# A change to a kernel

A Trainium2 kernel in Tile. Each change is traced through the code before it is run; then its result is given, and at the end why.

## The inputs

From the reference program:

~~~python
kernel_name = 'mk_conv_preact_d1_conv_nchw128_9bf02f'
def setup_inputs(seed: int = 0):
    np.random.seed(seed)
    _w = jnp.asarray
    def _rec_inputs():
        import jax
        import jax.numpy as jnp
        _gk = jax.random.key(seed)
        x = -0.000296 + 1 * jax.random.normal(jax.random.fold_in(_gk, 1), (160, 128, 32, 32), jnp.float32)
        return x
    x = _rec_inputs()
    def _L0_conv_setup():
        import jax, jax.numpy as jnp
        import numpy as np
        N = 5
        IN_CH = 128
        OUT_CH = 128
        K = 3
        STRIDE = 1
        PAD = 1
        RES_DENOS = (3.0, 5.0)
        def _ste_floor(v):
            return v + jax.lax.stop_gradient(jnp.floor(v) - v)
        key = jax.random.key(seed)
        kx, ku = jax.random.split(key)
        D = IN_CH * OUT_CH * K * K
        x = jax.random.normal(kx, (160, IN_CH, 32, 32), dtype=jnp.float32)
        U = jax.random.normal(ku, (N, D), dtype=jnp.float32) * jnp.sqrt(2.0 / D).astype(jnp.float32)
        return {'x': x, 'U': U}
    _L0_conv_all = _L0_conv_setup()
    _L0_conv_in = {k: v for k, v in _L0_conv_all.items() if k in ('U', )}
    del _L0_conv_all
    return {
        "x": x,
        "L0_conv_U": _L0_conv_in["U"],
    }
~~~

## The kernel

This version passes the check below.

~~~python
from contextlib import ExitStack
import concourse.bass as bass
import concourse.tile as tile
from concourse import mybir
from concourse._compat import with_exitstack
from concourse.masks import make_identity
F32 = mybir.dt.float32
I32 = mybir.dt.int32
MM = mybir.dt.float16
ALU = mybir.AluOpType
ACTF = mybir.ActivationFunctionType
AX = mybir.AxisListType
PSUM = bass.MemoryType.PSUM
N_SETS = 5
GROUP = 4
TAPS = 9
ROW = 3
EPS = 1e-5
NB = 2
LAST = 4
LIFT = 2.0**14
LEAST, MOST = 2.0**-10, 0.04
WIDEST = 40.0
class Steps:
    def __init__(self, nc, pool):
        self.nc = nc
        self.pool = pool
        self.s1, self.s2, self.lift = (self.col(tag) for tag in ("s1", "s2", "lift"))
        self.parts1, self.parts2 = (
            tuple(self.col(tag + part) for part in ("r", "n", "nhi", "nlo"))
            for tag in ("s1", "s2")
        )
        self.far = self.col("fari", I32)
    def col(self, tag, dt=F32):
        return self.pool.tile([self.nc.NUM_PARTITIONS, 1], dt, tag=tag, name=tag)
    def from_range(self, extg):
        nc, col = self.nc, self.col
        def divide_exact(tag, q1, a, m):
            q0, rem = col(tag + "q0"), col(tag + "rem")
            yield nc.vector.tensor_scalar_mul(q0, a, 1.0 / m)
            yield nc.vector.scalar_tensor_tensor(rem, q0, -(m - 1.0), a, ALU.mult, ALU.add)
            yield nc.vector.tensor_sub(rem, rem, q0)
            yield nc.vector.scalar_tensor_tensor(q1, rem, 1.0 / m, q0, ALU.mult, ALU.add)
        def parts(out, s):
            r, neg, hi, lo = out
            yield nc.vector.tensor_scalar_mul(neg, s, -1.0)
            yield nc.vector.reciprocal(r, s)
            yield nc.vector.tensor_single_scalar(
                hi.bitcast(I32), neg.bitcast(I32), -4096, op=ALU.bitwise_and
            )
            yield nc.vector.tensor_sub(lo, neg, hi)
        span = col("span")
        yield nc.vector.tensor_reduce(span, extg, AX.X, ALU.add)
        yield from divide_exact("s1", self.s1, span, 3.0)
        yield from parts(self.parts1, self.s1)
        yield from divide_exact("s2", self.s2, self.s1, 5.0)
        yield nc.vector.tensor_scalar_mul(self.lift, self.s2, LIFT)
        yield from parts(self.parts2, self.s2)
        self.span, self.big = span, col("big")
        yield nc.vector.tensor_reduce(self.big, extg, AX.X, ALU.max)
    def choose(self):
        nc, far = self.nc, self.col("far")
        nc.vector.scalar_tensor_tensor(
            far, self.span, WIDEST, self.big, ALU.mult, ALU.is_lt
        )
        for limit, op in ((MOST, ALU.is_gt), (LEAST, ALU.is_lt)):
            nc.vector.scalar_tensor_tensor(far, self.s2, limit, far, op, ALU.max)
        nc.vector.tensor_copy(self.far, far)
    def nearest(self, pool, v, parts, name, dt, by_scalar=False):
        tag = "ns" if by_scalar else "nn"
        n = pool.tile(list(v.shape), dt, tag=tag, name=f"{tag}_{name}")
        engine = self.nc.scalar.mul if by_scalar else self.nc.vector.tensor_scalar_mul
        engine(n, v, parts[0])
        return n
    def floor_div(self, k, v, n, t, below, parts):
        nc = self.nc
        r, _, hi, lo = parts
        yield nc.vector.scalar_tensor_tensor(t, n, hi, v, ALU.mult, ALU.add)
        yield nc.vector.scalar_tensor_tensor(t, n, lo, t, ALU.mult, ALU.add)
        yield nc.vector.scalar_tensor_tensor(t, t, r, n, ALU.mult, ALU.add)
        yield nc.vector.tensor_tensor(below, t, n, ALU.is_lt)
        yield nc.vector.tensor_sub(k, n, below)
    def quantise(self, pool, un, name, dt, by_scalar=False):
        ints = mybir.dt.int16 if dt == MM else I32
        yield (nn := self.nearest(pool, un, self.parts1, name, ints, by_scalar))
        tt, k1, k2, rest = (
            pool.tile(list(un.shape), kind, tag=tag, name=f"{tag}_{name}")
            for tag, kind in (("tt", F32), ("k1", dt), ("k2", dt), ("rest", F32))
        )
        below = pool.tile(list(un.shape), MM, tag="lt", name=f"lt_{name}") if dt == MM else tt
        yield from self.floor_div(k1, un, nn, tt, below, self.parts1)
        yield self.nc.vector.scalar_tensor_tensor(
            rest, k1, self.parts1[1], un, ALU.mult, ALU.add
        )
        yield (nn := self.nearest(pool, rest, self.parts2, name + "_2", ints))
        yield from self.floor_div(k2, rest, nn, tt, below, self.parts2)
        return k1, k2
def run(steps):
    while True:
        try:
            next(steps)
        except StopIteration as end:
            return end.value
def group_mean_matrix(nc, pool):
    P = nc.NUM_PARTITIONS
    gavg = pool.tile([P, P // GROUP, GROUP], F32, tag="gavg", name="gavg")
    nc.gpsimd.memset(gavg, 1.0 / GROUP)
    nc.gpsimd.affine_select(
        out=gavg, in_=gavg, compare_op=ALU.is_ge, fill=0.0, base=0,
        pattern=[[-GROUP, P // GROUP], [0, GROUP]], channel_multiplier=1,
    )
    nc.gpsimd.affine_select(
        out=gavg, in_=gavg, compare_op=ALU.is_ge, fill=0.0, base=GROUP - 1,
        pattern=[[GROUP, P // GROUP], [0, GROUP]], channel_multiplier=-1,
    )
    return gavg.rearrange("p g k -> p (g k)")
class Statistics:
    size = 1024
    def __init__(self, nc, small, psum, gavg, mhalf, nb, scale, name):
        self.nc, self.small, self.psum, self.gavg, self.mhalf = nc, small, psum, gavg, mhalf
        self.nb, self.scale, self.name = nb, scale, name
        self.mv = self.tile("mv", [nb, 2])
    def tile(self, tag, shape):
        return self.small.tile(
            [self.nc.NUM_PARTITIONS, *shape], F32, tag=tag, name=f"{tag}{self.name}"
        )
    def image(self, j, image):
        half = image.shape[1] // 2
        st = self.small.tile(
            [self.nc.NUM_PARTITIONS, 2, 6], F32, tag="st", name=f"st{self.name}_{j}"
        )
        for h in range(2):
            self.nc.vector.bn_stats(st[:, h, :], image[:, h * half : (h + 1) * half])
        both = self.tile("both", [2])
        self.nc.vector.bn_aggr(both, st)
        self.nc.vector.tensor_scalar_mul(self.mv[:, j, 0:1], both[:, 0:1], -1.0)
        self.nc.vector.tensor_scalar_mul(
            self.mv[:, j, 1:2], both[:, 1:2], float(image.shape[1])
        )
    def image_sum(self, j, image, junk):
        self.nc.scalar.activation(
            junk, image, ACTF.Copy, scale=-1.0 / image.shape[1],
            accum_out=self.mv[:, j, 0:1],
        )
    def image_square(self, j, image, junk):
        self.nc.scalar.activation(
            junk, image, ACTF.Square, bias=self.mv[:, j, 0:1],
            accum_out=self.mv[:, j, 1:2],
        )
    def means(self):
        self.pg = self.psum.tile(
            [self.nc.NUM_PARTITIONS, 2, self.nb], F32, tag="pg", name=f"pg{self.name}"
        )
        self.nc.tensor.matmul(
            self.pg[:, 0, :], self.gavg, self.mv[:, :, 0], start=True, stop=True
        )
    def deviations(self):
        nc, mv = self.nc, self.mv
        self.ngm = self.tile("ngm", [self.nb])
        nc.scalar.copy(self.ngm, self.pg[:, 0, :])
        self.dv = self.tile("dv", [self.nb])
        nc.gpsimd.tensor_tensor(self.dv, mv[:, :, 0], self.ngm, ALU.subtract)
        nc.gpsimd.tensor_scalar_mul(self.dv, self.dv, self.size**0.5)
        nc.gpsimd.tensor_tensor(self.dv, self.dv, self.dv, ALU.mult)
        nc.gpsimd.tensor_tensor(self.dv, self.dv, mv[:, :, 1], ALU.add)
    def variances(self):
        self.nc.tensor.matmul(self.pg[:, 1, :], self.gavg, self.dv, start=True, stop=True)
    def deviation(self):
        nc = self.nc
        ve = self.tile("ve", [self.nb])
        nc.scalar.activation(
            ve, self.pg[:, 1, :], ACTF.Copy, scale=1.0 / self.size, bias=EPS
        )
        self.rstd = self.tile("rstd", [self.nb])
        nc.gpsimd.tensor_tensor(self.rstd, ve, self.mhalf[:, : self.nb], ALU.pow)
    def scales(self):
        nc = self.nc
        nc.gpsimd.tensor_scalar_mul(self.rstd, self.rstd, self.scale)
        self.shift = self.tile("shift", [self.nb])
        nc.gpsimd.tensor_tensor(self.shift, self.ngm, self.rstd, ALU.mult)
        self.twice = self.tile("twice", [self.nb])
        nc.gpsimd.tensor_scalar_mul(self.twice, self.ngm, 2.0)
def general_path(tc, keep, steps, x, u, out):
    nc = tc.nc
    IMGS, C, H, W = x.shape
    P = nc.NUM_PARTITIONS
    xv = x.rearrange("(b n) c h w -> n c b (h w)", n=N_SETS)
    ov = out.rearrange("(b n) c h w -> n c b (h w)", n=N_SETS)
    uv = u.rearrange("n (o i k) -> n o i k", o=C, k=TAPS)
    far = nc.values_load(steps.far[0:1, 0:1], min_val=0, max_val=1)
    with tc.If(far > 0), ExitStack() as ctx:
        one = ctx.enter_context(tc.tile_pool(name="g_one", bufs=1))
        psum = ctx.enter_context(tc.tile_pool(name="g_psum", bufs=1, space=PSUM))
        ident = one.tile([P, P], F32, tag="ident", name="g_ident")
        make_identity(nc, ident)
        gavg = group_mean_matrix(nc, one)
        mhalf = one.tile([P, 1], F32, tag="mhalf", name="g_mhalf")
        nc.gpsimd.memset(mhalf, -0.5)
        pad = one.tile([P, H + 2, W + 2], F32, tag="pad", name="g_pad")
        nc.gpsimd.memset(pad, 0.0)
        for n in range(N_SETS):
            un = one.tile([P, C, TAPS], F32, tag="u", name=f"g_u{n}")
            nc.sync.dma_start(un, uv[n])
            wn = one.tile([P, C, TAPS], F32, tag="w", name=f"g_w{n}")
            k1, k2 = run(steps.quantise(one, un, f"g{n}", F32))
            nc.vector.tensor_scalar_mul(wn, k1, steps.s1)
            nc.vector.scalar_tensor_tensor(wn, k2, steps.s2, wn, ALU.mult, ALU.add)
            wt = one.tile([P, TAPS, C], F32, tag="wt", name=f"g_wt{n}")
            for k in range(TAPS):
                pt = psum.tile([P, C], F32, tag="pt", name=f"g_pt{n}_{k}")
                nc.tensor.transpose(pt, wn[:, :, k], ident)
                nc.scalar.copy(wt[:, k, :], pt)
            with tc.For_i(0, IMGS // N_SETS, 1) as b:
                xt = one.tile([P, H * W], F32, tag="xt", name=f"g_xt{n}")
                nc.sync.dma_start(xt, xv[n, :, bass.ds(b, 1), :])
                stats = Statistics(nc, one, psum, gavg, mhalf, 1, 1.0, f"g{n}")
                stats.image(0, xt)
                stats.means()
                stats.deviations()
                stats.variances()
                stats.deviation()
                stats.scales()
                nc.vector.tensor_scalar(
                    pad[:, 1 : H + 1, 1 : W + 1],
                    xt.rearrange("p (h w) -> p h w", w=W),
                    stats.ngm, stats.rstd, ALU.add, ALU.mult,
                )
                pc = psum.tile([P, 2, H * W // 2], F32, tag="pc", name=f"g_pc{n}")
                for tap in range(TAPS):
                    kh, kw = divmod(tap, 3)
                    for h in range(2):
                        r0 = h * (H // 2) + kh
                        nc.tensor.matmul(
                            pc[:, h, :].rearrange("p (h w) -> p h w", w=W),
                            wt[:, tap, :],
                            pad[:, r0 : r0 + H // 2, kw : kw + W],
                            start=(tap == 0),
                            stop=(tap == TAPS - 1),
                        )
                xh = xt.rearrange("p (h f) -> p h f", h=2)
                nc.vector.tensor_add(xh, xh, pc)
                nc.sync.dma_start(ov[n, :, bass.ds(b, 1), :], xt)
class Main:
    STAT_LEAD = 14
    LOAD_LEAD = 20
    STEADY = 7
    BY_VECTOR = (8, 10, 11, 14, 19, 24, 29, 34)
    EARLY = 8
    FIRST = 3
    COLS = (1, 0, 2)
    G, SUM, DIFF, MINUS_G2 = slice(0, 3), 3, 4, 5
    def __init__(self, tc, ctx, keep, x, u, out):
        nc = self.nc = tc.nc
        self.imgs, C, self.H, self.W = x.shape
        P = self.P = nc.NUM_PARTITIONS
        assert C == P and self.H * self.W == 1024
        self.per_set = self.imgs // N_SETS
        self.xv = x.rearrange("(b n) c h w -> n c b (h w)", n=N_SETS)
        self.ov = out.rearrange("(b n) c h w -> n c b (h w)", n=N_SETS)
        self.uv = u.rearrange("n (o i k) -> n o i k", o=C, k=TAPS)
        def pool(name, bufs, **kw):
            return ctx.enter_context(tc.tile_pool(name=name, bufs=bufs, **kw))
        self.const = pool("const", 1)
        self.qpool = pool("quant", 1)
        self.wpool = pool("weights", 2)
        self.upool = pool("u", 1)
        self.xpool = pool("x", 12)
        self.zpool = pool("z", 3)
        self.parts = pool("parts", 5)
        self.rows = pool("rows", 4)
        self.wide = pool("wide", 1)
        self.wide_parts = pool("wide_parts", 2)
        self.evac = pool("evac", 2)
        self.sums = pool("sums", 4)
        self.unread = pool("unread", 1)
        self.small = pool("small", 3)
        self.ps_eo = pool("ps_eo", 2, space=PSUM)
        self.ps_m = pool("ps_m", 1, space=PSUM)
        self.ps_stat = pool("ps_stat", 1, space=PSUM)
        self.ps_tr = pool("ps_tr", 1, space=PSUM)
        self.steps = Steps(nc, keep)
        self.chunks, self.z, self.hi, self.v, self.eo, self.m = {}, {}, {}, {}, {}, {}
        self.sum = {}
        self.wts = {}
        self.columns = []
        cuts = [0, 2, 4, 8, 12, 16, 20, *range(24, self.imgs + 1, 8)]
        self.groups = [range(a, b) for a, b in zip(cuts, cuts[1:])]
        self.group_of = {i: k for k, g in enumerate(self.groups) for i in g}
        self.stats = {}
    def place(self, i):
        return divmod(i, self.per_set)
    def space(self, name):
        return self.xpool.tile([self.P, NB, 1024], F32, tag="xt", name=name)
    def load_set(self, n):
        self.us[n] = self.upool.tile([self.P, self.P, TAPS], F32, tag="u", name=f"u{n}")
        self.nc.sync.dma_start(self.us[n], self.uv[n])
    def load(self, c, single=False):
        xt = self.space(f"xt{c}")
        self.chunks[c] = xt
        n, b = self.place(c * NB)
        if not single:
            self.nc.sync.dma_start(xt, self.xv[n, :, b : b + NB, :])
            return
        for j in range(NB):
            self.nc.sync.dma_start(xt[:, j, :], self.xv[n, :, b + j, :])
    def image(self, i):
        return self.chunks[i // NB][:, i % NB, :]
    def weight_range(self, us):
        nc, P = self.nc, self.P
        pieces = [us[0][:, : P // 2], us[0][:, P // 2 :], *us[1:]]
        ext = self.const.tile([P, 2, len(pieces)], F32, tag="ext", name="ext")
        for k, piece in enumerate(pieces):
            nc.vector.tensor_reduce(ext[:, 0, k : k + 1], piece, AX.XY, ALU.max)
            nc.vector.tensor_reduce(
                ext[:, 1, k : k + 1], piece, AX.XY, ALU.min, negate=True
            )
        ext1 = self.const.tile([P, 2], F32, tag="ext1", name="ext1")
        nc.vector.tensor_reduce(ext1, ext, AX.X, ALU.max)
        return ext1
    def over_partitions(self, ext1, ident):
        nc, P = self.nc, self.P
        rows = self.ps_tr.tile([1, 2, P], F32, tag="pt", name="rows")
        for k in range(2):
            nc.tensor.transpose(rows[:, k, :], ext1[:, k : k + 1], ident)
        top = self.const.tile([1, 2], F32, tag="top", name="top")
        nc.vector.tensor_reduce(top, rows, AX.X, ALU.max)
        spread = self.ps_tr.tile([P, 2], F32, tag="pt", name="spread")
        nc.tensor.matmul(spread, self.ones, top, start=True, stop=True)
        return spread
    def make_column(self, n, col, by_scalar=False):
        nc, P = self.nc, self.P
        un = self.us[n].rearrange("o i (r c) -> o i r c", c=ROW)[:, :, :, col]
        k1, k2 = yield from self.steps.quantise(self.qpool, un, f"{n}_{col}", MM, by_scalar)
        if n == 0:
            parts = ((k1, self.ident5), (k2, self.ident))
            self.keep_column(n, col, self.turn_column(n, col, parts))
        else:
            m = self.qpool.tile([P, P, ROW], MM, tag="m", name=f"m{n}_{col}")
            nc.vector.scalar_tensor_tensor(m, k1, 5.0, k2, ALU.mult, ALU.add)
            self.columns.append((n, col, ((m, self.ident),)))
            yield
    def turn_column(self, n, col, parts):
        nc, P = self.nc, self.P
        pt = self.ps_tr.tile([P, ROW, P], F32, tag="pt", name=f"pt{n}_{col}")
        for k in range(ROW):
            for j, (part, diagonal) in enumerate(parts):
                nc.tensor.matmul(
                    pt[:, k, :], part[:, :, k], diagonal,
                    start=(j == 0), stop=(j == len(parts) - 1),
                )
        return pt
    def keep_column(self, n, col, pt):
        nc, P = self.nc, self.P
        wt = self.wpool.tile([P, 6, P], MM, tag=f"wt{col}", name=f"wt{n}_{col}")
        half = self.qpool.tile([P, ROW, P], MM, tag="half", name=f"half{n}_{col}")
        outer = self.qpool.tile([P, P], MM, tag="outer", name=f"outer{n}_{col}")
        nc.scalar.mul(wt[:, self.G, :], pt, 2.0 / LIFT)
        nc.scalar.mul(half, pt, 1.0 / LIFT)
        nc.gpsimd.tensor_tensor(outer, half[:, 0, :], half[:, 2, :], ALU.add)
        nc.gpsimd.tensor_tensor(wt[:, self.SUM, :], outer, half[:, 1, :], ALU.add)
        nc.gpsimd.tensor_tensor(wt[:, self.DIFF, :], outer, half[:, 1, :], ALU.subtract)
        nc.gpsimd.tensor_scalar_mul(wt[:, self.MINUS_G2, :], wt[:, 2, :], -1.0)
        self.wts[n, col] = wt
    def by_vector(self, i):
        return i in self.BY_VECTOR
    def measure(self, i, stages=(0, 1)):
        k = self.group_of[i]
        g = self.groups[k]
        if k not in self.stats:
            self.stats[k] = Statistics(
                self.nc, self.small, self.ps_stat, self.gavg, self.mhalf, len(g),
                self.steps.lift, k,
            )
        st, j, image = self.stats[k], i - g.start, self.image(i)
        if self.by_vector(i):
            st.image(j, image)
            return
        for s in stages:
            junk = self.unread.tile([self.P, 1024], MM, tag="junk", name=f"junk{i}_{s}")
            (st.image_sum, st.image_square)[s](j, image, junk)
    def normalise(self, i):
        nc = self.nc
        st = self.stats[self.group_of[i]]
        j = i - self.groups[self.group_of[i]].start
        z = self.zpool.tile([self.P, 1024], F32, tag="z", name=f"z{i}")
        nc.scalar.activation(
            z, self.image(i), ACTF.Identity,
            bias=st.shift[:, j : j + 1], scale=st.rstd[:, j : j + 1],
        )
        self.z[i] = z
    def high_part(self, i):
        hi = self.parts.tile([self.P, self.H, self.W], MM, tag="hi", name=f"hi{i}")
        self.nc.scalar.copy(hi.rearrange("p h w -> p (h w)"), self.z[i])
        self.hi[i] = hi
    def combined(self, i):
        return self.STEADY <= i < self.imgs and i % 2 == 1
    def column_of(self, i):
        k = self.group_of[i]
        j = i - self.groups[k].start
        return self.stats[k], slice(j, j + 1)
    def outer_rows(self, i):
        nc, P, H, W = self.nc, self.P, self.H, self.W
        st, j = self.column_of(i)
        v = self.v[i] = self.wide.tile([P, 2048], F32, tag="v", name=f"v{i}")
        x = self.image(i)
        minus, last = st.ngm[:, j], (H - 1) * W
        nc.gpsimd.tensor_scalar(v[:, :W], x[:, W : 2 * W], minus, -1.0, ALU.add, ALU.mult)
        nc.gpsimd.tensor_scalar(
            v[:, last : H * W], x[:, last - W : last], minus, 1.0, ALU.add, ALU.mult
        )
    def combine(self, i):
        nc, H, W = self.nc, self.H, self.W
        st, j = self.column_of(i)
        v, x, last = self.v[i], self.image(i), (H - 1) * W
        nc.vector.tensor_sub(v[:, W:last], x[:, : last - W], x[:, 2 * W :])
        pairs = x.rearrange("p (i a w) -> p a i w", a=2, w=W)
        s, t = (v[:, k : k + 512].rearrange("p (i w) -> p i w", w=W) for k in (1024, 1536))
        nc.vector.scalar_tensor_tensor(
            s, pairs[:, 0], st.twice[:, j], pairs[:, 1], ALU.add, ALU.add
        )
        nc.vector.tensor_sub(t, pairs[:, 1], pairs[:, 0])
    def high_combined(self, i):
        st, j = self.column_of(i)
        vh = self.wide_parts.tile([self.P, 2048], MM, tag="vh", name=f"vh{i}")
        self.nc.scalar.mul(vh, self.v[i], st.rstd[:, j])
        self.hi[i] = vh
    def low_combined(self, i):
        st, j = self.column_of(i)
        vl = self.rows.tile([self.P, 2048], MM, tag="rows", name=f"vl{i}")
        self.nc.vector.scalar_tensor_tensor(
            vl, self.v[i], st.rstd[:, j], self.hi[i], ALU.mult, ALU.subtract
        )
        self.v[i] = vl
    def low_part(self, i):
        lo = self.los[i % len(self.los)]
        self.nc.vector.tensor_sub(
            lo[:, 1 : self.H + 1, :].rearrange("p h w -> p (h w)"),
            self.z.pop(i),
            self.hi[i].rearrange("p h w -> p (h w)"),
        )
        return lo
    def combinations(self, i):
        nc, P, H, W = self.nc, self.P, self.H, self.W
        lo = self.los[i % len(self.los)]
        rows = self.v[i] = self.rows.tile([P, 2048], MM, tag="rows", name=f"rows{i}")
        d, st = self.halves(rows)
        yield nc.vector.tensor_sub(d, lo[:, 0:H, :], lo[:, 2 : H + 2, :])
        pairs = lo[:, 1 : H + 1, :].rearrange("p (i a) w -> p a i w", a=2)
        yield nc.vector.tensor_add(st[:, 0], pairs[:, 0], pairs[:, 1])
        yield nc.vector.tensor_sub(st[:, 1], pairs[:, 1], pairs[:, 0])
    def halves(self, v):
        return (
            v[:, :1024].rearrange("p (h w) -> p h w", w=self.W),
            v[:, 1024:].rearrange("p (a i w) -> p a i w", a=2, w=self.W),
        )
    def taps(self, i, part, col, target, last, halves=(0, 1)):
        nc, H, W = self.nc, self.H, self.W
        tile, top = part
        n, _ = self.place(i)
        dw = col - 1
        c0, c1 = max(0, -dw), W - max(0, dw)
        for k in (1, 0, 2):
            for h in halves:
                h0 = h * (H // 2)
                r0, r1 = max(h0, 1 - k), min(h0 + H // 2, H + 1 - k)
                s0 = r0 + k - 1 + top
                nc.tensor.matmul(
                    target[:, h, r0 - h0 : r1 - h0, c0:c1],
                    self.wts[n, col][:, k, :],
                    tile[:, s0 : s0 + r1 - r0, c0 + dw : c1 + dw],
                    start=(i < self.FIRST and col == self.COLS[0] and k == 1 and top == 0),
                    stop=(last and k == 2),
                    skip_group_check=True,
                )
    def banks(self, pool, tag, i):
        return pool.tile([self.P, 2, self.H // 2, self.W], F32, tag=tag, name=f"{tag}{i}")
    def warm_up(self, count):
        zeros = self.los[3].rearrange("p h w -> p (h w)")
        if "warm" not in self.m:
            self.m["warm"] = self.banks(self.ps_m, "m", "warm")
        for _ in range(count):
            self.nc.tensor.matmul(
                self.m["warm"][:, 0].rearrange("p i w -> p (i w)"), zeros[:, :128],
                zeros[:, :512], start=True, stop=True,
            )
    def direct_hi(self, i, col):
        if i not in self.eo:
            self.eo[i] = self.banks(*((self.ps_eo, "eo") if i < 2 else (self.ps_m, "m")), i)
        self.taps(i, (self.hi[i], 0), col, self.eo[i], False)
    def direct_lo(self, i, col):
        lo = self.los[i % len(self.los)]
        self.taps(i, (lo, 1), col, self.eo[i], col == self.COLS[-1])
    def product(self, target, i, kind, source, col, start, stop):
        n, _ = self.place(i)
        dw = col - 1
        c0, c1 = max(0, -dw), self.W - max(0, dw)
        self.nc.tensor.matmul(
            target[:, :, c0:c1],
            self.wts[n, col][:, kind, :],
            source[:, :, c0 + dw : c1 + dw],
            start=start,
            stop=stop,
            skip_group_check=True,
        )
    def both(self, i):
        return [self.halves(v) for v in ([self.hi[i]] if self.combined(i) else []) + [self.v[i]]]
    def sums_of_pairs(self, i):
        m = self.m[i] = self.banks(self.ps_m, "m", i)
        both = self.both(i)
        for a, kind in enumerate((self.SUM, self.DIFF)):
            for col in self.COLS:
                for j, (_, st) in enumerate(both):
                    self.product(
                        m[:, a], i, kind, st[:, a], col,
                        col == self.COLS[0] and j == 0,
                        col == self.COLS[-1] and j == len(both) - 1,
                    )
    def conv(self, i, on_the_way):
        if self.FIRST < i < self.imgs - 1:
            self.sums_of_pairs(i + 1)
        for halves in ((0,), (1,)) if i == self.imgs - 1 else ((0, 1),):
            for col in self.COLS:
                if col == self.COLS[2] and i == self.FIRST:
                    self.sums_of_pairs(i + 1)
                if col != self.COLS[0] and halves[-1] == 1:
                    on_the_way(col)
                self.rest_of_column(i, col, halves)
        del self.v[i]
    def rest_of_column(self, i, col, halves):
        eo, both = self.eo[i], self.both(i)
        if not self.combined(i):
            self.taps(i, (self.hi[i], 0), col, eo, False, halves)
        for a, kind in enumerate((0, self.MINUS_G2)):
            for j, (d, _) in enumerate(both):
                for h in halves:
                    rows = slice(h * 16 + a, h * 16 + 16, 2)
                    to = eo[:, h].rearrange("p (i a) w -> p a i w", a=2)[:, a]
                    self.product(
                        to, i, kind, d[:, rows, :], col, False,
                        col == self.COLS[-1] and a == 1 and j == len(both) - 1,
                    )
    def leave(self, i):
        m2 = self.evac.tile([self.P, self.H // 2, self.W], F32, tag="m2", name=f"m2_{i}")
        self.nc.scalar.copy(m2, self.m[i][:, 1])
        self.m[i] = self.m[i], m2
    def pairs(self, i, between=lambda: None):
        nc = self.nc
        m, m2 = self.m.pop(i)
        eo = self.eo[i] = self.banks(self.ps_eo, "eo", i)
        rows = eo.rearrange("p h (i a) w -> p (h i) a w", a=2)
        nc.vector.tensor_add(rows[:, :, 0], m[:, 0], m2)
        between()
        nc.vector.tensor_sub(rows[:, :, 1], m[:, 0], m2)
    def by_hand(self, i):
        return i < self.FIRST or i >= self.imgs - LAST
    def residual(self, i):
        nc = self.nc
        eo = self.eo.pop(i).rearrange("p h r w -> p (h r w)")
        del self.hi[i]
        n, b = self.place(i)
        if not self.by_hand(i):
            self.sum[i] = self.sums.tile([self.P, 1024], F32, tag="sum", name=f"sum{i}")
            nc.scalar.mul(self.sum[i], eo, 0.5)
            return
        xj = self.image(i)
        halves = [slice(0, 512), slice(512, 1024)] if i == self.imgs - 1 else [slice(0, 1024)]
        for h in halves:
            nc.vector.scalar_tensor_tensor(
                xj[:, h], eo[:, h], 0.5, xj[:, h], ALU.mult, ALU.add
            )
            if i >= self.imgs - LAST:
                nc.sync.dma_start(self.ov[n, :, b, h], xj[:, h])
    def accumulate(self, i):
        if i in self.sum:
            self.nc.gpsimd.dma_start(self.image(i), self.sum.pop(i), accum_op=ALU.add)
    def store(self, i):
        if 0 <= i < self.imgs - LAST and i % NB == NB - 1:
            n, b = self.place(i)
            self.nc.sync.dma_start(
                self.ov[n, :, b - NB + 1 : b + 1, :], self.chunks[i // NB]
            )
    def run(self):
        nc, P = self.nc, self.P
        self.us = {}
        for n in range(N_SETS):
            if n == 0:
                un = self.upool.tile([P, P, TAPS], F32, tag="u", name="u0")
            else:
                un = self.space(f"range{n}").rearrange("p j e -> p (j e)")[:, : P * TAPS]
                un = un.rearrange("p (i k) -> p i k", k=TAPS)
            half = P // 2 if n == 0 else P
            for c in range(0, P, half):
                nc.sync.dma_start(un[:, c : c + half], self.uv[n][:, c : c + half])
            self.us[n] = un
        for c in range(6):
            self.load(c, single=c < 2)
        warm = self.const.tile([P, 1], F32, tag="warm", name="warm")
        nc.vector.memset(warm, 0.0)
        nc.scalar.copy(warm, warm)
        ident = self.const.tile([P, P], F32, tag="ident", name="ident")
        make_identity(nc, ident)
        self.ident = self.const.tile([P, P], MM, tag="ident16", name="ident16")
        nc.gpsimd.tensor_copy(self.ident, ident)
        self.ident5 = self.const.tile([P, P], MM, tag="ident5", name="ident5")
        nc.gpsimd.tensor_scalar_mul(self.ident5, ident, 5.0)
        self.gavg = group_mean_matrix(nc, self.const)
        self.mhalf = self.const.tile([P, 8], F32, tag="mhalf", name="mhalf")
        nc.gpsimd.memset(self.mhalf, -0.5)
        self.los = []
        for k in range(4):
            lo = self.const.tile([P, self.H + 2, self.W], MM, tag=f"lo{k}", name=f"lo{k}")
            nc.gpsimd.memset(lo, 0.0)
            self.los.append(lo)
        self.ones = self.const.tile([1, P], F32, tag="ones", name="ones")
        nc.vector.memset(self.ones, 1.0)
        spread = self.over_partitions(self.weight_range(list(self.us.values())), ident)
        def take(steps, count):
            for _ in range(count):
                next(steps, None)
        def measure(stage, *images):
            for i in images:
                self.measure(i, (stage,))
        def parts(i):
            self.normalise(i)
            self.high_part(i)
        chain = self.steps.from_range(spread)
        first, second, third = (
            self.make_column(0, col, by_scalar=col != self.COLS[0]) for col in self.COLS
        )
        for ahead in (8, 1, 1, 1, 1, 1, 3, 1, 1, 1):
            take(chain, ahead)
            take(first, 1)
        run(chain)
        measure(0, 0, 1)
        measure(1, 0, 1)
        self.stats[0].means()
        self.stats[0].deviations()
        measure(0, 2, 3)
        self.stats[0].variances()
        self.stats[0].deviation()
        take(second, 1)
        measure(1, 2)
        self.stats[0].scales()
        measure(1, 3)
        self.stats[1].means()
        self.stats[1].deviations()
        self.warm_up(14)
        parts(0)
        self.stats[1].variances()
        self.stats[1].deviation()
        self.stats[1].scales()
        self.normalise(1)
        run(first)
        self.warm_up(7)
        self.high_part(1)
        parts(2)
        take(second, 2)
        self.low_part(0)
        take(second, 2)
        self.low_part(1)
        take(second, 2)
        self.low_part(2)
        for i in range(self.FIRST):
            self.direct_hi(i, self.COLS[0])
        for i in range(self.FIRST):
            self.direct_lo(i, self.COLS[0])
        measure(0, 4, 5)
        take(third, 1)
        measure(1, 4)
        run(second)
        measure(1, 5)
        parts(3)
        measure(0, 6, 7)
        measure(1, 6, 7)
        for i in range(self.FIRST):
            self.direct_hi(i, self.COLS[1])
            if i == self.FIRST - 1:
                run(third)
            self.direct_lo(i, self.COLS[1])
        self.stats[2].means()
        self.stats[2].deviations()
        self.low_part(3)
        run(self.combinations(3))
        self.steps.choose()
        ready, middle, measured, loaded = [], [], self.EARLY, 6
        later, turned = iter(()), []
        for i in range(self.imgs):
            n, b = self.place(i)
            def on_the_way(col):
                if col == self.COLS[1]:
                    for st in ready:
                        st.means()
                    for *column, parts in self.columns:
                        turned.append((column, self.turn_column(*column, parts)))
                    self.columns.clear()
                if col == self.COLS[2]:
                    for st in middle:
                        st.variances()
            if i < self.FIRST:
                if i == self.FIRST - 1:
                    self.sums_of_pairs(self.FIRST)
                j = (i - 1) % self.FIRST
                self.direct_hi(j, self.COLS[2])
                self.direct_lo(j, self.COLS[2])
                if i == 0:
                    self.stats[2].variances()
                    self.stats[2].deviation()
                    self.stats[2].scales()
                for col in self.COLS:
                    on_the_way(col)
            else:
                j = i - 1
                self.conv(i, on_the_way)
            ahead = i + min(10 + i // 4, self.STAT_LEAD + 1)
            to_measure = range(measured, min(self.imgs, ahead))
            measured += len(to_measure)
            if n + 1 < N_SETS:
                if b == (2 if n == 0 else 0):
                    self.load_set(n + 1)
                if b == (4 if n == 0 else 2):
                    later = (s for col in self.COLS for s in self.make_column(n + 1, col))
            by_scalar = [k for k in to_measure if not self.by_vector(k)]
            by_vector = [k for k in to_measure if self.by_vector(k)]
            if i < self.FIRST:
                if i == 0:
                    measure(0, 8, 9, 10)
                    self.normalise(4)
                    self.high_part(4)
                if i == 2:
                    self.leave(3)
                    self.normalise(5)
                    measure(1, 9)
                    self.high_part(5)
                    self.pairs(3)
                    self.low_part(4)
                    run(self.combinations(4))
                self.residual(j)
                if i == 1:
                    measure(0, 11)
            else:
                rows = iter(())
                if self.combined(i + 2):
                    self.low_combined(i + 2)
                elif i + 2 < self.imgs:
                    self.low_part(i + 2)
                    take(later, 1)
                    rows = self.combinations(i + 2)
                    take(rows, 2)
                if i > self.FIRST and self.by_hand(j):
                    self.residual(j)
                for k in by_scalar:
                    self.measure(k, (0,))
                if i > self.FIRST and not self.by_hand(j):
                    self.residual(j)
                    self.accumulate(j)
                if self.combined(i + 4):
                    self.outer_rows(i + 4)
                part = i + 3 < self.imgs and not self.combined(i + 3)
                if i + 1 < self.imgs:
                    self.leave(i + 1)
                if part:
                    self.normalise(i + 3)
                    self.high_part(i + 3)
                if self.combined(i + 3):
                    self.high_combined(i + 3)
                for k in by_scalar:
                    self.measure(k, (1,))
            for st in middle:
                st.deviation()
                st.scales()
            for st in ready:
                st.deviations()
            for column, pt in turned:
                self.keep_column(*column, pt)
            turned = []
            if i >= self.FIRST:
                if i + 1 < self.imgs:
                    self.pairs(i + 1, lambda: take(rows if i % 2 == 0 else later, 1))
                run(rows)
                if self.combined(i + 4):
                    self.combine(i + 4)
                else:
                    take(later, 1)
                if b == self.per_set - 4:
                    run(later)
            middle, ready = ready, []
            if i >= self.FIRST:
                measure(0, *by_vector)
            for k in to_measure:
                group = self.group_of[k]
                if k + 1 == self.groups[group].stop:
                    ready.append(self.stats[group])
            self.store(i - 2)
            while loaded * NB < min(self.imgs, i + self.LOAD_LEAD):
                self.load(loaded)
                loaded += 1
        self.residual(self.imgs - 1)
@with_exitstack
def preact_conv_kernel(
    ctx: ExitStack,
    tc: tile.TileContext,
    x: bass.AP,
    u: bass.AP,
    out: bass.AP,
):
    keep = ctx.enter_context(tc.tile_pool(name="keep", bufs=1))
    with ExitStack() as main_ctx, tc.manual_schedule():
        main = Main(tc, main_ctx, keep, x, u, out)
        main.run()
    general_path(tc, keep, main.steps, x, u, out)
_INS = ["x", "L0_conv_U"]
_OUTS = [((160, 128, 32, 32), "float32")]
def kernel(**inputs):
    import numpy as _np
    import concourse.bacc as _bacc
    import concourse.tile as _tile
    from concourse import mybir as _mybir
    from concourse.bass_utils import run_bass_kernel_spmd as _run
    nc = _bacc.Bacc("TRN2", target_bir_lowering=False, num_devices=1)
    arrays, args = {}, []
    for name in _INS:
        a = _np.ascontiguousarray(inputs[name])
        arrays[f"in_{name}_dram"] = a
        args.append(nc.dram_tensor(f"in_{name}_dram", a.shape, _mybir.dt.from_np(a.dtype), kind="ExternalInput").ap())
    for i, (shape, dtype) in enumerate(_OUTS):
        dt = _mybir.dt.from_np(_np.dtype(dtype))
        args.append(nc.dram_tensor(f"out_{i}_dram", shape, dt, kind="ExternalOutput").ap())
    with _tile.TileContext(nc) as tc:
        preact_conv_kernel(tc, *args)
    r = _run(nc, [arrays], core_ids=[0])
    got = tuple(r.results[0][f"out_{i}_dram"] for i in range(len(_OUTS)))
    return got[0]
~~~

## The check

Each version is built for the chip and then run in the instruction-level simulator with its race detector on. The run must end, and the outputs must be finite and agree with the reference within bounds. A version can fail by a data race, a semaphore race, a deadlock, NaN or inf, wrong values, a read of memory that it has not written, or a refusal by the build. The simulator fills memory that was never written with NaN and refuses most reads of bytes that still belong to an earlier tile. Tile gives a tile its slot at its first write; tiles of one tag take their slots in the order in which the code first writes them, while other ready work may be reordered; a deadlock over slots is found when the kernel is built.

## Change 1, to the kernel above

~~~diff
--- before.py
+++ after.py
@@ -245,6 +245,7 @@
     LOAD_LEAD = 20
     STEADY = 7
     BY_VECTOR = (8, 10, 11, 14, 19, 24, 29, 34)
+    THIRDS = 146
     EARLY = 8
     FIRST = 3
     COLS = (1, 0, 2)
@@ -279,7 +280,8 @@
         self.ps_stat = pool("ps_stat", 1, space=PSUM)
         self.ps_tr = pool("ps_tr", 1, space=PSUM)
         self.steps = Steps(nc, keep)
-        self.chunks, self.z, self.hi, self.v, self.eo, self.m = {}, {}, {}, {}, {}, {}
+        self.pair = self.ps_m.tile([P, 2, self.H // 2, self.W], F32, tag="m", name="m")
+        self.chunks, self.z, self.hi, self.v, self.eo, self.m2 = {}, {}, {}, {}, {}, {}
         self.sum = {}
         self.wts = {}
         self.columns = []
@@ -393,7 +395,9 @@
         self.nc.scalar.copy(hi.rearrange("p h w -> p (h w)"), self.z[i])
         self.hi[i] = hi
     def combined(self, i):
-        return self.STEADY <= i < self.imgs and i % 2 == 1
+        if i < self.STEADY or i >= self.imgs:
+            return False
+        return i % 2 == 1 if i < self.THIRDS else i % 3 != 1
     def column_of(self, i):
         k = self.group_of[i]
         j = i - self.groups[k].start
@@ -472,20 +476,18 @@
                     stop=(last and k == 2),
                     skip_group_check=True,
                 )
-    def banks(self, pool, tag, i):
-        return pool.tile([self.P, 2, self.H // 2, self.W], F32, tag=tag, name=f"{tag}{i}")
+    def bank_pair(self, i):
+        return self.ps_eo.tile([self.P, 2, self.H // 2, self.W], F32, tag="eo", name=f"eo{i}")
     def warm_up(self, count):
         zeros = self.los[3].rearrange("p h w -> p (h w)")
-        if "warm" not in self.m:
-            self.m["warm"] = self.banks(self.ps_m, "m", "warm")
         for _ in range(count):
             self.nc.tensor.matmul(
-                self.m["warm"][:, 0].rearrange("p i w -> p (i w)"), zeros[:, :128],
+                self.pair[:, 0].rearrange("p i w -> p (i w)"), zeros[:, :128],
                 zeros[:, :512], start=True, stop=True,
             )
     def direct_hi(self, i, col):
         if i not in self.eo:
-            self.eo[i] = self.banks(*((self.ps_eo, "eo") if i < 2 else (self.ps_m, "m")), i)
+            self.eo[i] = self.bank_pair(i) if i < 2 else self.pair
         self.taps(i, (self.hi[i], 0), col, self.eo[i], False)
     def direct_lo(self, i, col):
         lo = self.los[i % len(self.los)]
@@ -505,9 +507,9 @@
     def both(self, i):
         return [self.halves(v) for v in ([self.hi[i]] if self.combined(i) else []) + [self.v[i]]]
     def sums_of_pairs(self, i):
-        m = self.m[i] = self.banks(self.ps_m, "m", i)
+        m = self.pair
         both = self.both(i)
-        for a, kind in enumerate((self.SUM, self.DIFF)):
+        for a, kind in ((1, self.DIFF), (0, self.SUM)):
             for col in self.COLS:
                 for j, (_, st) in enumerate(both):
                     self.product(
@@ -541,16 +543,16 @@
                     )
     def leave(self, i):
         m2 = self.evac.tile([self.P, self.H // 2, self.W], F32, tag="m2", name=f"m2_{i}")
-        self.nc.scalar.copy(m2, self.m[i][:, 1])
-        self.m[i] = self.m[i], m2
+        self.nc.scalar.copy(m2, self.pair[:, 1])
+        self.m2[i] = m2
     def pairs(self, i, between=lambda: None):
         nc = self.nc
-        m, m2 = self.m.pop(i)
-        eo = self.eo[i] = self.banks(self.ps_eo, "eo", i)
+        m1, m2 = self.pair[:, 0], self.m2.pop(i)
+        eo = self.eo[i] = self.bank_pair(i)
         rows = eo.rearrange("p h (i a) w -> p (h i) a w", a=2)
-        nc.vector.tensor_add(rows[:, :, 0], m[:, 0], m2)
+        nc.vector.tensor_add(rows[:, :, 0], m1, m2)
         between()
-        nc.vector.tensor_sub(rows[:, :, 1], m[:, 0], m2)
+        nc.vector.tensor_sub(rows[:, :, 1], m1, m2)
     def by_hand(self, i):
         return i < self.FIRST or i >= self.imgs - LAST
     def residual(self, i):
~~~

### Trace

**Step 1. Hunks in order.**
- `THIRDS = 146`: a new constant.
- `__init__`: `self.pair`, one tile of `ps_m` (tag "m", bufs 1, [128,2,16,32] F32, 4 KiB, two banks), replaces the per-image "m" tiles. `self.m` becomes `self.m2`.
- `combined`: from image 146 on, `i % 3 != 1` replaces oddness. This touches tags "v" (`wide`, 1), "vh" (`wide_parts`, 2), "rows" (4), "hi" and "z".
- `bank_pair`, `warm_up`, `direct_hi`: warm-up and image 2 use `self.pair`.
- `sums_of_pairs`: writes `self.pair`, with DIFF (bank 1) before SUM (bank 0).
- `leave`, `pairs`: read `self.pair` and `self.m2`.

**Step 2. Names and PSUM space.** `self.ps_m`, `P`, `self.H` and `self.W` are all set before the `self.pair` line. `self.m` has no remaining reader: `warm_up`, `direct_hi`, `sums_of_pairs`, `leave` and `pairs` all changed. `banks` has no remaining caller either. The banks are 4 for "eo", 2 for "m", 1 for "pg" and 1 for "pt", which makes 8 as before.

**Step 3. Does image 2 lose its sums when the pair is reused?** `warm_up` writes `self.pair[:, 0]` before any `direct_hi`. `direct_hi(2, 1)` starts with k == 1, col 1, full rows and columns in both banks, so each bank is overwritten. At loop trip 0, j = (0-1) % 3 = 2, so the last column of image 2 is added and `self.residual(j)` reads it. `self.sums_of_pairs(self.FIRST)` runs at trip 2. The read precedes the overwrite in the code, and both name the same tile, so the tracked dependency orders them. Image 2 is safe.

**Step 4. Steady trips on the pair.** Trip 2 issues sums(3), `leave(3)`, `pairs(3)`. Trip 3 issues sums(4) inside `conv(3)` at `col == self.COLS[2]`, then `leave(4)`, `pairs(4)`. Trip 4 issues sums(5) first. In trip 50, sums(51) come first, then `leave(51)` and `pairs(51)`. In trip 158, sums(159) are the last ones, because trip 159 fails `i < self.imgs - 1`. Every read of image i+1 comes before the sums of i+2.

The DIFF matmuls may now run in bank 1 while the Vector engine still reads bank 0. The Trainium skill's PSUM page says different banks do not collide. SUM in bank 0 waits for both vector reads, which same-tile tracking covers.

**Step 5. Accumulation flags after the swap of a.** The start flag sits on `col == self.COLS[0] and j == 0`, which is column 1 with c0 = 0 and c1 = 32, so all 512 words of that bank. It clears only its own bank, since `m[:, a]` is exactly 2 KiB. DIFF still reads `st[:, 1]` and SUM reads `st[:, 0]`. The values hold.

**Step 6. Which images are combined now?** Below 146 the odd ones are: 141, 143, 145. From 146: 146 % 3 = 2 yes, 147 % 3 = 0 yes, 148 % 3 = 1 no, 149 and 150 yes, 151 no, then 152, 153, 155, 156, 158 and 159 yes. For the first time neighbours are combined, and 145, 146, 147 come three in a row. The pipeline of one combined image c is:
- trip c-4: `outer_rows(c)` (GpSimd, first write of v), then `combine(c)` (Vector);
- trip c-3: `high_combined(c)` (Scalar reads v);
- trip c-2: `low_combined(c)` (Vector reads v for the last time, writes "rows").

**Step 7. Does one "v" slot suffice for odd images?** In trip 139, `low_combined(141)` is issued at the top and `outer_rows(143)` later. The last read of v141 precedes the first write of v143, so `self.wide = pool("wide", 1)` is just enough with a spacing of two.

**Step 8. The same slot for 145 and 146.**
- Trip 141: `low_combined(143)`, `outer_rows(145)`, `combine(145)`. v145 holds the slot.
- Trip 142: `self.combined(144)` is false, so `low_part(144)` and part of its combinations. Then `self.combined(i + 4)` with 146 is true: `outer_rows(146)` asks `self.wide` for a new tile, and its first GpSimd write needs v145's slot. Then `high_combined(145)` reads v145, and at the end of the trip `combine(146)` writes v146 on the Vector engine.
- Trip 143: `low_combined(145)` reads v145 on the Vector engine.

v145 can be released only after `low_combined(145)` in trip 143. That instruction stands behind `combine(146)` in the Vector engine's order, and `combine(146)` writes a tile that has no slot until v145 is released. The Trainium skill gives the Vector queue as strict FIFO. The chain is closed: `combine(146)` waits for the slot, the slot for `low_combined(145)`, and `low_combined(145)` for `combine(146)`.

**Step 9. Could a reordering dissolve the cycle?** If `low_combined(145)` were moved ahead of `combine(146)`, the slot would free. `low_combined(145)` needs only v145, vh145, the group's `rstd` (which `high_combined(145)` reads too) and a "rows" slot, so it would be ready. But `Main` runs inside `tc.manual_schedule()`, whose name says that the written order is kept. Its body is not printed, so this is the remaining uncertainty. The exact fit in step 7 (`low_combined` at the top, `outer_rows` after it) is consistent with a kept order.

**Step 10. "vh" with two slots.** vh145 is written in trip 142, vh146 in 143, vh147 in 144. vh145 is last read by `conv(145)` in trip 145. The third request thus comes one trip before the release. The Scalar engine would stall at `high_combined(147)`. `leave(145)` stands before it in trip 144, and the tensor work of trip 145 needs vh146 and the low part of 146, both issued earlier. This place alone need not close a cycle, but it is tight. In any case it lies after trip 142.

**Step 11. "rows" and the other consumers.** `both(i)` uses hi and v if combined, otherwise v alone, and `rest_of_column` tests the same predicate, so producer and consumer agree for every i. "rows" tiles are written at trip i-2 and read in `conv(i)`, so about three live among four slots. `outer_rows(i)` reads stats at trip i-4 as before, and trip 142 uses statistics of group 144..151, measured by then. No further fault arises here.

**Step 12. Weighing.** The shared PSUM pair is ordered by tracked accesses and holds. The first fault is the single `wide` slot: the first write of v146 in trip 142 comes before the last read of v145 in trip 143, with `combine(146)` and `low_combined(145)` both on the Vector engine. The forecast is a deadlock over slots found at build. Only a scheduler that reorders inside the manual section would let it pass.

Verdict before the run: it deadlocks (chance of passing: 9 in 100).

### Result

The version deadlocked.

~~~text
DeadlockException: Deadlock detected!
Tile v146_9767 (needed by I-9768, InstTensorScalarPtr from kernel.py::411) is waiting for a slot of tag 'v' of pool 'wide' (bufs=1); all of that tag's slots are held by v145_9698.
If the tiles on a line above must be live at the same time, raise bufs= for their tag or give some of them another tag.
  line 830, in kernel: with _tile.TileContext(nc) as tc:
~~~

## Trying a fix

Step 8 found this fault: v146_9767 is `outer_rows(146)`'s tile and v145_9698 holds the only `wide` slot (bufs=1). Two slots cover neighbours. Step 10's `vh` needs three for 145 to 147; `sums` and `rows` can supply the space.

~~~diff
--- before.py
+++ after.py
@@ -269,9 +269,9 @@
         self.zpool = pool("z", 3)
         self.parts = pool("parts", 5)
-        self.rows = pool("rows", 4)
-        self.wide = pool("wide", 1)
-        self.wide_parts = pool("wide_parts", 2)
+        self.rows = pool("rows", 3)
+        self.wide = pool("wide", 2)
+        self.wide_parts = pool("wide_parts", 3)
         self.evac = pool("evac", 2)
-        self.sums = pool("sums", 4)
+        self.sums = pool("sums", 2)
         self.unread = pool("unread", 1)
         self.small = pool("small", 3)
~~~

`low_combined(c - 2)` precedes `outer_rows(c)`, so two `v` slots suffice; three `vh` slots hold 145 to 147. These add 8 + 4 KiB; two fewer `sum` tiles and one fewer `rows` tile return 12 KiB. `rows` has two live tiles when the next is due, and each `sum` is handed to its DMA in the same trip. A race on the shared PSUM pair, hidden by the build failure, is the remaining risk, and a small one. Chance of passing: 86 in 100.

The patched version passed the check.

The run confirms that two `v`, three `vh`, three `rows` and two `sum` slots build and run together; the patched version was not run on a chip. The patch cures the fault for the check and keeps every combined image. It gives up slack: a third scaled sum now waits for an earlier accumulating DMA, and `rows` loses a slot. The need for the third `vh` slot was not tested alone.

## Why change 1 failed

The deciding rule is that a slot, given at a tile's first write, stays taken until the old tile's last access; it comes from the stated Tile rules and the message. Before the change, combining odd images only kept that order: `low_combined(c)` stood in trip c-2, ahead of the next combined image's `outer_rows` in the same trip, so one `v` slot was enough.

On a chip. The build stops while the instructions are being ordered, so no program exists and nothing reaches a chip.

The trace in hindsight. Step 8 decided it, with step 7 supplying the spacing of two. The message names the GpSimd write in `outer_rows` as the waiting instruction, which step 8 also named. Step 9 rested on the name of `tc.manual_schedule()`, whose body is not printed; the result settles that no reordering freed the slot. Step 10's doubt, `vh147` asking in trip 144 while `vh145` is read until trip 145, is not settled: `wide_parts` with two slots beside a repaired `wide` was not run. The patched version has three slots there and so lacks that doubt.

To carry over. When a change makes a pipelined tile be needed for neighbouring iterations instead of every second one, compare for each tag the trip of the next tile's first write with the trip and engine order of the old tile's last read, against `bufs`.
